# A change to a kernel

A Trainium2 kernel in raw Bass. Each change is traced through the code before it is run; then its result is given, and at the end why.

## The inputs

The reference program's inputs, by name, type and shape:

~~~text
x: float32 [6250, 256]
src: int32 [100000]
dst: int32 [100000]
L0_gnn_W1: float32 [6, 256, 256]
L0_gnn_b1: float32 [6, 256]
L0_gnn_g1: float32 [6, 256]
L0_gnn_be1: float32 [6, 256]
L0_gnn_W2: float32 [6, 256, 256]
L0_gnn_b2: float32 [6, 256]
L0_gnn_g2: float32 [6, 256]
L0_gnn_be2: float32 [6, 256]
L0_mix_kln_weight: float32 [8, 1, 32]
L0_mix_kln_bias: float32 [8, 1, 32]
L0_mix_vln_weight: float32 [8, 1, 32]
L0_mix_vln_bias: float32 [8, 1, 32]
L0_ffn_Wr: float32 [256, 8]
L0_ffn_br: float32 [8]
L0_ffn_W1: float32 [8, 256, 256]
L0_ffn_b1: float32 [8, 256]
L0_ffn_g1: float32 [8, 256]
L0_ffn_be1: float32 [8, 256]
L0_ffn_m1: float32 [8, 256]
L0_ffn_v1: float32 [8, 256]
L0_ffn_W2: float32 [8, 256, 256]
L0_ffn_b2: float32 [8, 256]
L0_ffn_g2: float32 [8, 256]
L0_ffn_be2: float32 [8, 256]
L0_ffn_m2: float32 [8, 256]
L0_ffn_v2: float32 [8, 256]
L0_ffn_Wo: float32 [8, 256, 256]
L0_ffn_bo: float32 [8, 256]
~~~

## The kernel

This version passes the check below. Parts that the changes do not touch are left out, as marked.

~~~python
import concourse.bass as bass
from concourse import mybir
from contextlib import ExitStack
P = 128
LANES = 16
def gps_layer(nc, N, E, x, src, dst, dst_next, base, gnn_w1, gnn_w2, gnn_par, mix_par, ffn_w, ffn_par, ffn_wr, ffn_br,
              ffn_bo, out):
    fp32, i32 = mybir.dt.float32, mybir.dt.int32
    bf16, i16, u8, f32r = mybir.dt.bfloat16, mybir.dt.int16, mybir.dt.uint8, mybir.dt.float32r
    ALU, ACT, AX = mybir.AluOpType, mybir.ActivationFunctionType, mybir.AxisListType
    D = gnn_w1.shape[3]
    FB = D // P
    L = gnn_w1.shape[0]
# ... lines 14 to 29 left out
    S = NC
    ST = ET // S
    GJ = 4
    QS = [0, 3, 6, 9]
# ... lines 34 to 40 left out
    N1 = S * G1
    GPS = len(QS)
    NGR = S * GPS
# ... lines 44 to 46 left out
    BP, BU = AT // BJ - 1, len(BUILDS)
    NBLD = S * BU
    BR = 3
    HB = [(0, 17), (17, 33), (33, 49)]
    BC = len(HB)
# ... lines 52 to 54 left out
    NBLK0 = NC * DU0
    QD = [0, 3, 6, 9, 12]
    N0 = N1 + (S - DU0) * GD
    NGR0 = NGR + (S - DU0) * len(QD)
    HALF0, MIX0, MIX_LAG = 2, 3, 3
    SETS = [(c, t0, t1) for c in range(NC) for t0, t1 in ((0, TA), (TA, CT))]
    CA = 4
    NAC = 3
    NL = 3
    PRE, NDG, W1G, W2A = 6, 74, 75, 3
# ... lines 65 to 70 left out
    assert all((b - a) * BW <= 512 for a, b in HB) and W1G > NDG and W1G + 2 * NC - 4 >= (S - 1) * G1 + QS[1] + 2
    assert W1G + 2 * NC - 2 < N1 and HN >= P
# ... lines 73 to 83 left out
    with ctx:
# ... lines 85 to 92 left out
        LD_AT = AC_AT + (NAC - 1) * AC_BYTES
# ... lines 94 to 112 left out
        assert 2 * QUAD_BYTES + AC_BYTES <= RB_AT and NT * UW <= RB_AT and len(Ac) == NAC
# ... lines 114 to 125 left out
        off_f, off_bad = temp(NBLD), temp(NBLD)
# ... lines 127 to 129 left out
        wide = temp(BR * BJ * NT * BW, bf16, 2).rearrange("p (i j n) -> p i j n", i=BR, j=BJ)
        assert place[0] <= YC_AT + YC_BYTES
        place[0] = YC_AT + YC_BYTES
        srcoh = temp(BR * BJ * P, bf16, 2).rearrange("p (i j n) -> p i j n", i=BR, j=BJ)
# ... lines 134 to 178 left out
        off_i = sb("off_i", [P, NBLD], i32)
        step_i = sb("step_i", [P, NBLD], i32)
# ... lines 181 to 189 left out
        par = sb("par", [P, L, 6, FB])
# ... lines 191 to 240 left out
        s_oh, s_gh, s_gl, s_mmq, s_ev, s_gt, s_add = (sem(f"s_{n}") for n in ("oh", "gh", "gl", "mmq", "ev", "gt", "add"))
        s_sh, s_sl, s_ac, s_dn, s_dad = (sem(f"s_{n}") for n in ("sh", "sl", "ac", "dn", "dad"))
        s_am, s_doh, s_dmm, s_aev = (sem(f"s_{n}") for n in ("am", "doh", "dmm", "aev"))
# ... lines 244 to 246 left out
        s_par, s_z1, s_z1e, s_bst, s_bn, s_bnsq, s_bnr, s_a1, s_z2, s_z2e = (
# ... lines 248 to 265 left out
        HALVES = 2 * NC
        W1_PARTS = HALVES + 1
        LAST_PART = (NC - 1) * CN + 2 * P
        LAND_USES = [(NBLK - k + NL - 1) // NL for k in range(NL)]
        LAND_USES0 = [(NBLK0 - k + NL - 1) // NL for k in range(NL)]
        def first_layer(l):
            return isinstance(l, int) and l == 0
        def units(l):
            return DU0 if first_layer(l) else S
        def quads(l):
            return N0 if first_layer(l) else N1
        def quads_before(l):
            return 0 if first_layer(l) else l * N1 + N0 - N1
        def groups_before(l):
            return 0 if first_layer(l) else l * NGR + NGR0 - NGR
        def blocks_before(l):
            return 0 if first_layer(l) else l * NBLK + NBLK0 - NBLK
        def tile_of(n):
            if n >= N1:
                u, q = divmod(n - N1, GD)
                return (DU0 + u) * ST + GS + q * GJ
            return n // G1 * ST + n % G1 * GJ
        def tiles(n):
            q, end, total = (n % G1, G1, GS) if n < N1 else ((n - N1) % GD, GD, AT)
# ... lines 290 to 292 left out
        SLOT_TILES = [sum(tiles(n) for n in range(q, N1, RQ)) for q in range(RQ)]
        GROUPS = [(u * G1 + a, u * G1 + b - 1) for u in range(S) for a, b in zip(QS, QS[1:] + [G1])]
        GROUPS += [(N1 + u * GD + a, N1 + u * GD + b - 1) for u in range(S - DU0) for a, b in zip(QD, QD[1:] + [GD])]
        GROUP_OF = [g for g, (a, b) in enumerate(GROUPS) for _ in range(a, b + 1)]
        def ends_group(n):
            return GROUP_OF[n] if 0 <= n < N0 and GROUPS[GROUP_OF[n]][1] == n else None
        CHUNKS = [4, 5, 6, 0, 1, 2, 3]
        def row_buffer(pos):
            return CHUNKS[pos % NRB] % NRB
# ... lines 302 to 305 left out
        def loaded(l, pos):
            i = row_buffer(pos)
            first = [p for p in range(NC) if row_buffer(p) == i]
            if first_layer(l):
                return (first.index(pos) + 1) * LANES
            later = [p for p in first if p >= NRB]
            return (len(first) + (l - 1) * len(later) + later.index(pos) + 1) * LANES
# ... lines 313 to 319 left out
        def halves_before(l):
            return range(0, 0 if first_layer(l) else PRE)
        def halves_at(l, n):
            if first_layer(l):
                j, m = n - N1 - HALF0, N0 - N1 - HALF0
                return range(j * 2 * NBLK0 // m, (j + 1) * 2 * NBLK0 // m) if j >= 0 else range(0)
            m = 2 * NBLK - PRE
            return range(PRE + min(n, NDG) * m // NDG, PRE + min(n + 1, NDG) * m // NDG)
        def set_at(n, lag):
            last = N0 - 1 - MIX_LAG - N1
            starts = [N1 + MIX0 + i * (last - MIX0) // (len(SETS) - 1) for i in range(len(SETS))]
            return starts.index(n - lag) if n - lag in starts else None
        def build_tiles(B):
            t, n = BUILDS[B % BU]
            return B // BU * AT + t, n
        def builds_at(n):
            return range(min(n, N1 - 1) * NBLD // (N1 - 1), min(n + 1, N1 - 1) * NBLD // (N1 - 1))
        def half_cols(c, h):
# ... lines 338 to 348 stand in the diff
            return bank[4 + g % 2]
        def build_bank(B, c):
            return bank[((0, 1, 6), (2, 3, 7))[B % 2][c]]
        PRODUCTS = ("p1", "p2", "p6", "p7", "p5", "p3", "p4")
        ACT_PARTS = ("p1", "c11", "c22", "c12", "c21")
        SUMS = ("c11", "v", "w", "c22", "u", "c12", "c21")
        READ_BY = {"p2": "c11", "p6": "v", "p7": "w", "p5": "u", "p3": "c12", "p4": "c21"}
        NSH = len(biased)
        FV0, FA0, FB0 = len(SUMS), CT, NSH
        def product(n, second, name):
            return (2 * n + second) * len(PRODUCTS) + PRODUCTS.index(name) + 1
        def product_bank(e, second, name):
            return bank[((2 * e + second) * len(PRODUCTS) + PRODUCTS.index(name)) % 4]
        def act_part(n, second, name):
            return (2 * n + second) * len(ACT_PARTS) + ACT_PARTS.index(name) + 1
        def summed(n, second, name):
            return (2 * n + second) * len(SUMS) + SUMS.index(name) + 1 + FV0
# ... lines 366 to 372 left out
        def _(sp):
# ... lines 374 to 394 left out
            def load_rows(l, pos):
                c = CHUNKS[pos]
                if pos >= NRB:
                    hold(sp, s_sl, l * NC + pos - NRB + 1)
                    if first_layer(l):
                        hold(sp, s_mv, (pos - NRB + 1) * 2 * N_MV)
                if not first_layer(l):
                    hold(sp, s_yd[c % NRB], stored(l, c + (NC - 1 - c) // NRB * NRB))
                sp.dma_start(Rb[row_buffer(pos)], y_t[:, c * CT:(c + 1) * CT, :]).then_inc(s_rl[row_buffer(pos)], LANES)
            def load_block(l, k):
                if k >= NL:
                    hold(sp, s_ac, 2 * blocks_before(l) + 2 * (k - NL) + 2)
                elif not first_layer(l):
                    hold(sp, s_ac, 2 * blocks_before(l))
                sp.dma_start(Land[k % NL].rearrange("p t w -> p (t w)"), adjacency[k % units(l), CHUNKS[k // units(l)]]
                             ).then_inc(s_ap[k % NL], LANES)
            def dense_loads(l):
                u = units(l)
                for k in range(NL, NC * u):
                    if k % u == (u + 2) // 2 and NRB <= k // u + 2 < NC:
                        load_rows(l, k // u + 2)
                    load_block(l, k)
            def stray_indices(l):
                if first_layer(l):
                    sp.wait_ge(s_flag, 1)
                strays = sp.value_load(flag[0:1, 0:1], min_val=0, max_val=ET * P)
                with sp.If(strays):
                    with sp.Fori(0, LG) as g:
# ... lines 423 to 429 stand in the diff
            for c in range(NC):
                if c + 2 < NC:
                    sp.wait_ge(s_xn, (c + 1) * CT)
                    sp.dma_start(xin[c % 2], x_t[:, (c + 2) * CT:(c + 3) * CT, :]).then_inc(s_x[c + 2], LANES)
                sp.wait_ge(s_zx, 2 * (c + 1))
                sp.dma_start(xn_cols[:, :, c * CN:(c + 1) * CN], Zt[:, :, c * CN:(c + 1) * CN]).then_inc(s_xt, LANES)
            sp.wait_ge(s_map, 4)
            sp.dma_start(src_rows, idx[:, :]).then_inc(s_sr, LANES)
            sp.wait_ge(s_sr, LANES)
            stray_indices(0)
            for i in range(2):
                sp.wait_ge(s_xs[i], (NC + 1 - i) // 2 * LANES)
            sp.wait_ge(s_fl[1], S // 2 * LANES)
            for pos in range(NRB):
                load_rows(0, pos)
# ... lines 445 to 452 left out
                for k in range(NL):
                    load_block(l, k)
                for c in range(NC):
                    store_rows(l, c)
                stray_indices(l)
                dense_loads(l)
            with sp.Fori(1, L - 1) as l:
                layer(l)
                load_weights(l)
            with sp.Fori(L - 1, L) as l:
                layer(l)
# ... lines 464 to 470 stand in the diff
                if c >= 2:
                    sp.wait_ge(s_ftr, (c - 1) * CT)
                sp.dma_start(mixin[c % 2], xn_cols[:, :, c * CN:(c + 1) * CN]).then_inc(s_mixin[c % 2], LANES)
                if c == 1:
                    for k in range(3):
                        for e in range(X):
                            sp.dma_start(We[:, k, e, :, :], ffn_w[k, e]).then_inc(s_wf, LANES)
            sp.wait_ge(s_logit, NC)
            sp.dma_start(bo_b, ffn_bo.partition_broadcast(P)).then_inc(s_bo, LANES)
            with sp.Fori(0, NC - 1) as c:
                sp.wait_ge(s_fa, FA0 + (c + 1) * X * CT)
# ... lines 482 to 490 left out
        def _(pool):
# ... lines 492 to 540 left out
            def gather(l, n):
                rows, s_rows, _ = gathered(l, n)
                turn = RQ0 if first_layer(l) else RQ
                if n >= turn:
                    hold(pool, s_mmq, quads_before(l) + n - turn + 1)
# ... lines 546 to 585 left out
            with pool.Fori(1, L) as l:
# ... lines 587 to 639 left out
        def _(pe):
# ... lines 641 to 654 left out
            def rows_of_h(l):
                for c in range(NC):
                    for m in range(YP):
                        parts = len(FIRST_ROWS) - 1
                        if c == 0 and 2 * m in FIRST_ROWS:
                            pe.wait_ge(s_h, (l - 1) * (NC - 1 + parts) + FIRST_ROWS.index(2 * m) + 1)
                        elif c > 0 and m == 0:
# ... lines 662 to 670 left out
            def quad(l, n):
                g, q = GROUP_OF[n], n % 2
                first, last_ = (n == e for e in GROUPS[g])
                pe.wait_ge(s_oh, quads_before(l) + n + 1)
                if first and g >= 2:
                    pe.wait_ge(s_add, groups_before(l) + g - 1)
                rows, s_rows, there = gathered(l, n)
                if first_layer(l):
                    pe.wait_ge(s_rows, there)
                else:
                    pe.wait_ge(s_gl, (l - 1) * N1 + n + 1)
                for j in range(tiles(n)):
                    start, stop = first and j == 0, last_ and j == tiles(n) - 1
                    if first_layer(l):
                        last = mm(group_bank(g)[:, 0:D], onehot[:, q, j, :].bitcast(fp32), rows[:, j, :],
                                  start=start, stop=stop)
                    else:
                        last = mm(group_bank(g)[:, 0:2 * D], onehot[:, q, j, :],
                                  Gsp[n % RQ][:, j, :, :].rearrange("p k f -> p (k f)"), start=start, stop=stop)
                last.then_inc(s_mmq, 1)
            def group_columns(l, g):
# ... lines 692 to 698 stand in the diff
                    with pe.Fori(0, LG) as g:
                        for j in range(EJ):
                            hold(pe, s_stray[j], (l * LG + g + 1) * LANES)
                        with pe.Fori(0, NT) as w:
                            n = (l * LG + g) * NT + w
                            pe.wait_ge(s_loh, n + 1)
                            for j in range(EJ):
                                last = mm(bank[7][:, 0:D], onehotL[:, j, :], stray_rows(l)[:, j, :],
                                          start=(j == 0), stop=(j == EJ - 1))
                            last.then_inc(s_lmm, 1)
                            pe.wait_ge(s_lev, n + 1)
                            for b in range(FB):
# ... lines 711 to 713 left out
            def build_adjacency(B):
                u, q, i = B // BU, B % BU, B % BR
                d = pe.value_load(step_i[0:1, B:B + 1], min_val=0, max_val=BW - 1) if q else None
                for c, (h0, h1) in enumerate(HB):
                    dest = build_bank(B, c)[:, 0:(h1 - h0) * BW]
                    if B >= 2:
                        pe.wait_ge(s_aev, (B - 2) * BC + c + 1)
                    t, n = build_tiles(B)
                    for j in range(n):
                        if c == 0:
                            pe.wait_ge(s_doh, 2 * (t + j + 1))
                        last = mm(dest, srcoh[:, i, j, :], wide[:, i, j, h0 * BW:h1 * BW],
                                  start=(j == 0), stop=(j == n - 1 and (n > 1 or not q)))
                        if q and j == 0:
                            k, e = (B - 1) % BR, build_tiles(B - 1)[1] - 1
                            first = mm(dest.rearrange("p (h w) -> p h w", w=BW)[:, :, 0], srcoh[:, k, e, :],
# ... lines 730 to 736 stand in the diff
                    pe.wait_ge(s_aev, NBLD * BC)
                    pe.wait_ge(s_mone, 2)
                c, t0, t1 = SETS[i]
                for t in range(t1 - t0):
                    for b in range(FB):
                        last = mm(bank[6 + b][:, 0:P + 1], mxc[i % 2][:, t, 1 + b * P:1 + (b + 1) * P],
                                  mxc[i % 2][:, t, b * (P + 1):(b + 1) * (P + 1)], start=(i == 0 and t == 0),
                                  stop=(i == len(SETS) - 1 and t == t1 - t0 - 1))
                last.then_inc(s_kv, 1)
            def mix_totals():
                pe.wait_ge(s_kvc, 5)
# ... lines 748 to 755 left out
            def dense_half(l, x_):
                k, h = x_ // 2, x_ % 2
                pos = k // units(l)
                if h == 0:
                    if k % units(l) == 0:
                        pe.wait_ge(s_sl, l * NC + pos + 1)
                    if k >= 2:
                        pe.wait_ge(s_dad, (blocks_before(l) + k - 1) * FB)
                pe.wait_ge(s_ac, 2 * blocks_before(l) + x_ + 1)
                for i in range(CA) if h == 0 else range(CA, CT):
                    for s in range(2):
# ... lines 767 to 773 stand in the diff
                if first_layer(l):
                    if i == 0:
                        pe.wait_ge(s_add, NGR0)
                elif i == W1_PARTS - 1:
                    pe.wait_ge(s_add, groups_before(l) + NGR)
                elif i == W1_PARTS - 2:
                    pe.wait_ge(s_add, groups_before(l) + NGR - 1)
                elif x_ == HALVES - 1:
                    pe.wait_ge(s_add, groups_before(l) + (S - 1) * GPS)
                elif h == 0:
                    pe.wait_ge(s_add, groups_before(l) + (c + 1) * GPS + 1)
                if i == 0:
                    pe.wait_ge(s_dad, blocks_before(l + 1) * FB)
                    hold(pe, s_w1, (l + 1) * LANES)
                if i >= 2:
                    last = max(k for k in range(i) if W1_ORDER[k][3] == h)
                    pe.wait_ge(s_z1e, l * W1_PARTS + last + 1)
                for fo in range(FB):
# ... lines 792 to 815 stand in the diff
                    if first_layer(l) and i == 1:
                        mix_totals()
            def w2_stage(l):
                hold(pe, s_w2, (l + 1) * LANES)
                for c in range(NC):
                    for h in range(2):
                        if c > 0 and h == 0 or c == 0 and h == 1:
                            pe.wait_ge(s_a1, l * (NC + 2) + c + FB + h + (c > 0))
                        n0, n1 = half_cols(c, h)
                        if c > 0:
                            pe.wait_ge(s_z2e, l * HALVES + 2 * c + h - 1)
                        for fo in range(FB):
                            for b in range(FB):
                                if c == h == fo == 0:
                                    pe.wait_ge(s_a1, l * (NC + 2) + b + 1)
                                last = mm(bank[2 * h + fo][:, 0:HN], W2[:, b, fo * P:(fo + 1) * P],
                                          Zt[:, b, n0:n1], start=(b == 0), stop=(b == FB - 1))
# ... lines 833 to 850 left out
            for l in range(1, L):
# ... lines 852 to 889 left out
            def hidden(c, e, second):
# ... lines 891 to 899 left out
                for i, name in enumerate(PRODUCTS):
# ... lines 901 to 910 left out
                    elif i > 4:
# ... lines 912 to 927 left out
            def ffn_step(c, e, final):
# ... lines 929 to 931 left out
                elif not final:
# ... lines 933 to 941 left out
        def _(act):
# ... lines 943 to 952 left out
                    last.then_inc(s_zx, 1)
            def affine(c, func, s, n0=0, n1=CN, each=False):
                for b in range(FB):
                    z = Zt[:, b, c * CN + n0:c * CN + n1]
                    last = af(z, z, func, bias=bsh[:, b:b + 1], scale=bsc[:, b:b + 1])
                    if each or b == FB - 1:
                        last.then_inc(s, 1)
            def rows_of_h():
                for a, b in zip(FIRST_ROWS, FIRST_ROWS[1:]):
                    affine(0, ACT.Relu, s_h, a * P, b * P)
                for c in range(1, NC):
# ... lines 964 to 970 stand in the diff
                    act.wait_ge(s_rc, ((l - 1) * NC + CHUNKS[pos] + 1) * YP)
                nc.scalar.copy(Ych[pos % 2][:, :, 0, :], Rb[row_buffer(pos)]).then_inc(s_sh, 1)
            def quad_high(l, n):
                rows, s_rows, there = gathered(l, n)
                act.wait_ge(s_rows, there)
                if n >= RQ:
                    act.wait_ge(s_mmq, quads_before(l) + n - RQ + 1)
                nc.scalar.copy(Gsp[n % RQ][:, 0:tiles(n), 0, :], rows[:, 0:tiles(n), :]).then_inc(s_gh, 1)
            def cast_half(l, x_):
                k, h = x_ // 2, x_ % 2
                if h == 0:
# ... lines 982 to 995 stand in the diff
                    last = nc.scalar.copy(Zt[:, fo, n0:n1], z1_bank(h, fo)[:, 0:n1 - n0])
                last.then_inc(s_z1e, 1)
            def bn_sqrt(n):
                act.wait_ge(s_bn, n * N_BN + FB)
                af(bsd[:, :], bmv[:, :, 1], ACT.Sqrt, bias=eps_bn[:, 0:1]).then_inc(s_bnsq, 1)
            def w2_stage(l, first):
                def evict(c):
                    for h in range(2):
                        n0, n1 = half_cols(c, h)
                        act.wait_ge(s_z2, (l * HALVES + 2 * c + h + 1) * FB)
                        for fo in range(FB):
                            if 2 * c + h == HALVES - 1:
                                act.wait_ge(s_bst, ((l + 1) * (W1_PARTS + HALVES) - 1) * FB + fo + 1)
                            last = nc.scalar.copy(Zt[:, fo, n0:n1], bank[2 * h + fo][:, 0:HN])
# ... lines 1010 to 1024 left out
                    act.wait_ge(s_bnr, 2 * l + 2)
            def mixing(i):
                act.wait_ge(s_mv, i * N_MV + 5)
                m = (SETS[i][2] - SETS[i][1]) * HEADS
                af(mh[:, 2, 0:m], mh[:, 1, 0:m], ACT.Sqrt, scale=1.0 / (HC - 1)).then_inc(s_msq, 1)
            def clear_block(u):
                if u >= 2:
                    act.wait_ge(s_fl[u % 2], u // 2 * LANES)
                nc.scalar.copy(Aclear[u % 2], zero[:, 0:1].broadcast_to([P, NT * UW // 4])).then_inc(s_am, 1)
            def move_adjacency(B):
                u, q = B // BU, B % BU
                w = BW if build_tiles(B)[1] == BJ else BWL
# ... lines 1037 to 1046 stand in the diff
                act.wait_ge(s_aev, (u + 1) * BU * BC)
                act.dma_start(adjacency[u].rearrange("c p w -> p c w"),
                              Abuf[u % 2].rearrange("p (c t) w -> p c (t w)", c=NC)).then_inc(s_fl[u % 2], LANES)
            def gather_stage(l):
                if first_layer(l):
                    clear_block(0)
                    for B in range(NBLD):
                        move_adjacency(B)
                        if B % BU == BU // 2 and B // BU + 1 < S:
# ... lines 1056 to 1062 stand in the diff
                    cast_half(l, x_)
                    if x_ % 2 and k % units(l) == 1 and k // units(l) + 1 < NC:
                        high_terms(l, k // units(l) + 1)
                high_terms(l, 0)
                if first_layer(l):
                    for n in range(N1, N0):
                        for x_ in halves_at(l, n):
                            half(x_)
                        if set_at(n, 1) is not None:
                            mixing(set_at(n, 1))
                else:
# ... lines 1074 to 1082 stand in the diff
                    evict_z1(l, i)
            def normalised(c):
                ln_sqrt(c)
                act.wait_ge(s_lsh, c + 1)
                if c >= 2:
                    act.wait_ge(s_tr, 2 * (c - 1))
                    act.wait_ge(s_xs[c % 2], c // 2 * LANES)
                for k in range(CT):
                    af(xn2[c % 2][:, k, :], xin[c % 2][:, k, :], ACT.Identity, bias=lsh[:, c % 2, k:k + 1],
                       scale=lsc[:, c % 2, k:k + 1]).then_inc(s_xn, 1)
                act.wait_ge(s_xn, (c + 1) * CT)
                act.dma_start(y_t[:, c * CT:(c + 1) * CT, :], xn2[c % 2]).then_inc(s_xs[c % 2], LANES)
# ... lines 1095 to 1109 left out
            for l in range(1, L):
# ... lines 1111 to 1114 left out
            w2_stage(L - 1, False)
# ... lines 1116 to 1158 left out
        def _(dve):
# ... lines 1160 to 1195 left out
            def low_terms(l, pos):
                dve.wait_ge(s_sh, l * NC + pos + 1)
                tt(Ych[pos % 2][:, :, 1, :], Rb[row_buffer(pos)], Ych[pos % 2][:, :, 0, :].bitcast(fp32),
                   ALU.subtract).then_inc(s_sl, 1)
            def quad_low(l, n):
                dve.wait_ge(s_gh, (l - 1) * N1 + n + 1)
                m = tiles(n)
                tt(Gsp[n % RQ][:, 0:m, 1, :], gathered(l, n)[0][:, 0:m, :], Gsp[n % RQ][:, 0:m, 0, :].bitcast(fp32),
                   ALU.subtract).then_inc(s_gl, 1)
            def one_hots(l, n):
                t = tile_of(n)
                if n >= 2:
                    dve.wait_ge(s_mmq, quads_before(l) + n - 1)
                for j in range(tiles(n)):
                    last = tsc(onehot[:, n % 2, j, :], iota[:, :], rel[:, t + j:t + j + 1], None, ALU.is_equal)
                last.then_inc(s_oh, 1)
# ... lines 1212 to 1218 stand in the diff
                    tsc(srcoh[:, i, j, :], iota16[:, 0:P], slo[:, t:t + 1], None, ALU.is_equal).then_inc(s_doh, 1)
                    tsc(wide[:, i, j, :], iota16[:, :], key[:, t:t + 1], None, ALU.is_equal).then_inc(s_doh, 1)
            def mix_ones():
                dve.wait_ge(s_fl[(S - 1) % 2], (S - 1) // 2 * LANES + LANES)
                for i in range(2):
                    V.tensor_copy(mxc[i][:, :, ::MW - 1], ones[:, 0:TA * 2].rearrange("p (t o) -> p t o", o=2)
                                  ).then_inc(s_mone, 1)
            def mix_set(i, second):
                c, t0, t1 = SETS[i]
                n, m = t1 - t0, (t1 - t0) * HEADS
                hv = lambda a: a.rearrange("p t (h c) -> p t h c", c=HC)
                mv = lambda k: mh[:, k, 0:m].rearrange("p (t h) -> p t h", h=HEADS)
# ... lines 1231 to 1263 left out
                step(stt(mvec, bv, float(N), mvec, ALU.mult, ALU.add))
                for b in range(FB):
                    m, f = kvacc[:, b, :], slice(b * P, (b + 1) * P)
                    step(tt(m, m, wv[:, f], ALU.mult))
                    step(stt(m, bv[:, f], mcol[:, 0, b:b + 1], m, ALU.mult, ALU.add))
                    step(tsc(m, m, mcol[:, 1, b:b + 1], None, ALU.mult))
                    step(stt(m, mvec[:, f], mcol[:, 2, b:b + 1], m, ALU.mult, ALU.add))
                    step(tt(m, m, headmask[:, :], ALU.mult))
                for b in range(FB):
                    last = tt(kvacc[:, b, :], kvacc[:, b, :], ident[:, :], ALU.add)
                last.then_inc(s_mm, 1)
# ... lines 1275 to 1281 stand in the diff
                    V.tensor_reduce(grow[:, g % 2, :], group_bank(g)[:, 0:2 * D].rearrange("p (k f) -> p f k", k=2),
                                    AX.X, ALU.add).then_inc(s_ev, 1)
# ... lines 1284 to 1290 stand in the diff
                    dve.wait_ge(s_dad, blocks_before(l) * FB + dense)
                win = Zt[:, :, ds(first, P)]
                tt(win, win, group_bank(g)[:, 0:D].rearrange("p (b w) -> p b w", b=FB),
                   ALU.add).then_inc(s_add, 1)
# ... lines 1295 to 1301 stand in the diff
                    if not (first_layer(l) and k == 0 and b == 0):
                        dve.wait_ge(s_dad, (blocks_before(l) + k) * FB + b)
                    win = Zt[:, b, ds(first, UW)]
                    tt(win, win, bank[2 * (k % 2) + b][:, 0:UW], ALU.add).then_inc(s_dad, 1)
            def part_stats(k, n0, n1):
                for b in range(FB):
                    V.bn_stats(bst[:, b, k, :], Zt[:, b, n0:min(n1, N)]).then_inc(s_bst, 1)
            def bank_stats(k, h, n, there, value):
                for b in range(FB):
                    dve.wait_ge(there, value + b + 1)
                    V.bn_stats(bst[:, b, k, :], z1_bank(h, b)[:, 0:n]).then_inc(s_bst, 1)
            def z1_stats(l, i):
                _, n0, n1, h = W1_ORDER[i]
                if i < W1_PARTS - 1:
# ... lines 1316 to 1322 stand in the diff
                    with dve.Fori(0, LG) as g:
                        with dve.Fori(0, NT) as w:
                            n = (l * LG + g) * NT + w
                            V.tensor_scalar(relL[:, :], rest[:, ds(g * EJ, EJ)], wstart[:, ds(w, 1)], None,
                                            ALU.subtract).then_inc(s_lr, 1)
                            dve.wait_ge(s_lr, n + 1)
                            V.tensor_tensor(onehotL, iota[:, :].unsqueeze(1).broadcast_to([P, EJ, P]),
                                            relL[:, :].unsqueeze(2).broadcast_to([P, EJ, P]),
                                            ALU.is_equal).then_inc(s_loh, 1)
                            dve.wait_ge(s_lmm, n + 1)
                            V.tensor_copy(grow[:, 0, :], bank[7][:, 0:D]).then_inc(s_lev, 1)
# ... lines 1334 to 1339 left out
            def gather_stage(l):
                dense = [0]
                def after_half(x_, groups):
                    if x_ % 2:
                        add_dense(l, x_ // 2, groups)
                        dense[0] += FB
                        if x_ // 2 % units(l) == 2 and x_ // 2 // units(l) + 1 < NC:
                            low_terms(l, x_ // 2 // units(l) + 1)
# ... lines 1348 to 1353 left out
                for n in range(quads(l)):
                    if first_layer(l) and n < N1:
                        for B in builds_at(n):
                            build_one_hots(B)
                    elif not first_layer(l):
# ... lines 1359 to 1361 left out
                    if ends_group(n - 1) is not None:
                        group_rows(l, ends_group(n - 1))
                    for x_ in halves_at(l, n - 1) if n > 0 else ():
                        after_half(x_, added)
                    if ends_group(n - 2) is not None:
                        add_group(l, ends_group(n - 2), dense[0])
                        added += 1
                    if n > 1 and w1_at(l, n - 2) is not None:
                        z1_stats(l, w1_at(l, n - 2))
                    if first_layer(l):
                        if n == N1:
                            low_terms(l, 0)
                        if set_at(n, 0) == 0:
                            mix_ones()
                        if set_at(n, 2) is not None:
                            mix_set(set_at(n, 2), True)
                        if set_at(n, 0) is not None:
                            mix_set(set_at(n, 0), False)
                g = GROUP_OF[quads(l) - 1]
                group_rows(l, g)
                for x_ in halves_at(l, quads(l) - 1):
                    after_half(x_, added)
                if g > added:
                    add_group(l, g - 1, dense[0])
                add_group(l, g, dense[0])
                one_hots(l + 1, 0)
                if first_layer(l):
                    mix_sums()
                for i in w1_rest(l):
                    z1_stats(l, i)
                    if first_layer(l) and i == 1:
                        mix_matrix()
            def bn_coefficients(l, second):
                n, o, parts = 2 * l + second, 3 * second, (W1_PARTS, HALVES)[second]
                hold(dve, s_bst, (l * (W1_PARTS + HALVES) + W1_PARTS + second * HALVES) * FB)
                step = steps(s_bn, n * N_BN, N_BN)
                for b in range(FB):
                    step(V.bn_aggr(bmv[:, b, :], bst[:, b, 0:parts, :].rearrange("p a s -> p (a s)")))
                step(tt(bmu[:, :], bmv[:, :, 0], parl[:, o, :], ALU.add))
                step(tt(bmu[:, :], parl[:, o, :], bmu[:, :], ALU.subtract))
                dve.wait_ge(s_bnsq, n + 1)
                step(V.reciprocal(brs[:, :], bsd[:, :]))
# ... lines 1404 to 1407 left out
            def w2_stage(l):
                bn_coefficients(l, 0)
                for c in range(NC):
                    for h in range(2):
# ... lines 1412 to 1414 left out
                        else:
                            bank_stats(2 * c + h, h, N - half_cols(c, h)[0], s_z2, (l * HALVES + 2 * c + h) * FB)
# ... lines 1417 to 1443 left out
            def group_windows():
# ... lines 1445 to 1450 left out
                for a, b, n in ((0, GS, GPS), (GS, ST, len(QD))):
                    m = (TG + [ST])[TG.index(a) + 1] - a
# ... lines 1453 to 1566 left out
            for l in range(1, L):
# ... lines 1568 to 1607 left out
            def hidden(n, e, second):
                dest = (h1T, h2T)[second]
                c11, c12, c21, c22 = (block_of(dest, i, h) for i in range(FB) for h in range(2))
                def plus(name, to, a, needs, product_):
                    dve.wait_ge(s_fh, product(n, second, product_))
                    if needs is None:
# ... lines 1614 to 1645 left out
def kernel(**inputs):
# ... lines 1647 to 1652 left out
    L = a["L0_gnn_W1"].shape[0]
    X = a["L0_ffn_W1"].shape[0]
    FB = D // P
# ... lines 1656 to 1697 left out
~~~

## The check

Each version is built for the chip and then run in the instruction-level simulator with its race detector on. The run must end, and the outputs must be finite and agree with the reference within bounds. A version can fail by a data race, a semaphore race, a deadlock, NaN or inf, wrong values, a read of memory that it has not written, or a refusal by the build. The simulator fills memory that was never written with NaN and refuses most reads of bytes that still belong to an earlier tile.

## Change 1, to the kernel above

~~~diff
--- before.py
+++ after.py
@@ -338,11 +338,32 @@
             return c * CN + h * HN, c * CN + (h + 1) * HN
         W1_ORDER = [(x_, *half_cols(x_ // 2, x_ % 2), x_ % 2) for x_ in (*range(HALVES - 2), HALVES - 1)]
         W1_ORDER += [(HALVES - 2, (NC - 1) * CN, LAST_PART, 0), (HALVES - 2, LAST_PART, (NC - 1) * CN + HN, 1)]
+        def w1_step(i):
+            return W1G + i + (i == W1_PARTS - 2)
         def w1_at(l, n):
-            i = n - W1G
-            return i if not first_layer(l) and 0 <= i < W1_PARTS - 1 else None
+            at_ = [w1_step(i) for i in range(W1_PARTS - 1)]
+            return at_.index(n) if not first_layer(l) and n in at_ else None
         def w1_rest(l):
             return range(0 if first_layer(l) else W1_PARTS - 1, W1_PARTS)
+        STEP_OF = {x_: n for n in range(N1) for x_ in halves_at(1, n)}
+        def dense_done(l, x_):
+            if first_layer(l):
+                return s_dn, x_ + 1
+            if x_ < PRE:
+                return s_dn, 2 * NBLK0 + (l - 1) * PRE + x_ + 1
+            return s_mmq, quads_before(l) + STEP_OF[x_] + 1
+        def columns_done(l, g):
+            if first_layer(l):
+                return s_gt, g + 1
+            if g == NGR - 1:
+                return s_gt, NGR0 + l
+            return s_mmq, quads_before(l) + GROUPS[g][1] + 2
+        def z1_done(l, i):
+            if first_layer(l):
+                return s_z1, (i + 1) * FB
+            if i == W1_PARTS - 1:
+                return s_z1, (W1_PARTS + l) * FB
+            return s_mmq, quads_before(l) + w1_step(i) + 1
         def pair_tiles(m):
             return 2 if m < YP - 1 else CT - 2 * (YP - 1)
         def group_bank(g):
@@ -423,7 +444,7 @@
                         sp.wait_ge(s_ladd, 1 + (l * LG + g) * NT)
                         sp.dma_start(idxL[:, :], src_rows[:, ds(g * EJ, EJ)]).then_inc(s_lix, LANES)
             def load_weights(l):
-                sp.wait_ge(s_z1, (l + 1) * W1_PARTS * FB)
+                sp.wait_ge(s_z1, (W1_PARTS + l) * FB)
                 sp.dma_start(W1[:, :, :], gnn_w1[ds(l + 1, 1)].rearrange("l p b f -> (l p) b f")).then_inc(s_w1, LANES)
                 sp.wait_ge(s_z2, (l + 1) * HALVES * FB)
                 sp.dma_start(W2[:, :, :], gnn_w2[ds(l + 1, 1)].rearrange("l p b f -> (l p) b f")).then_inc(s_w2, LANES)
@@ -464,7 +485,7 @@
             sp.wait_ge(s_sl, L * NC)
             sp.wait_ge(s_sh, L * NC)
             sp.wait_ge(s_mmq, quads_before(L))
-            sp.wait_ge(s_dn, 2 * blocks_before(L))
+            sp.wait_ge(s_dn, 2 * NBLK0 + (L - 1) * PRE)
             for c in range(NC):
                 sp.dma_start(Xrow[:, c * CT:(c + 1) * CT, :], x_t[:, c * CT:(c + 1) * CT, :]).then_inc(s_x[c], LANES)
             for c in range(NC):
@@ -692,7 +713,8 @@
                 pe.wait_ge(s_ev, groups_before(l) + g + 1)
                 for b in range(FB):
                     last = tr(group_bank(g)[:, b * P:(b + 1) * P], grow[:, g % 2, b * P:(b + 1) * P], ident[:, :])
-                last.then_inc(s_gt, 1)
+                if columns_done(l, g)[0] is s_gt:
+                    last.then_inc(s_gt, 1)
             def general_pass(l):
                 strays = pe.value_load(flag[0:1, 0:1], min_val=0, max_val=ET * P)
                 with pe.If(strays):
@@ -730,7 +752,7 @@
                                        wide[:, k, e, h0 * BW:h1 * BW].rearrange("p (h w) -> p h w", w=BW)[
                                            :, :, ds(d, 1)].rearrange("p h o -> p (h o)"), start=False, stop=(n == 1))
                             last = first if n == 1 else last
-                    last.then_inc(s_dmm, 1)
+                last.then_inc(s_dmm, 1)
             def mix_products(i):
                 pe.wait_ge(s_mv, (i + 1) * N_MV)
                 if i == 0:
@@ -767,7 +789,8 @@
                         for b in range(FB):
                             last = mm(bank[2 * (k % 2) + b][:, 0:UW], Ych[pos % 2][:, i, s, b * P:(b + 1) * P],
                                       Ac[x_ % NAC][:, i - CA * h, :], start=(i == 0 and s == 0), stop=(i == CT - 1 and s == 1))
-                last.then_inc(s_dn, 1)
+                if dense_done(l, x_)[0] is s_dn:
+                    last.then_inc(s_dn, 1)
             def w1_part(l, i):
                 x_, n0, n1, h = W1_ORDER[i]
                 c = x_ // 2
@@ -792,24 +815,29 @@
                     for b in range(FB):
                         last = mm(z1_bank(h, fo)[:, 0:n1 - n0], W1[:, b, fo * P:(fo + 1) * P], Zt[:, b, n0:n1],
                                   start=(b == 0), stop=(b == FB - 1))
-                    last.then_inc(s_z1, 1)
+                    if z1_done(l, i)[0] is s_z1:
+                        last.then_inc(s_z1, 1)
             def gather_stage(l):
                 general_pass(l)
                 for x_ in halves_before(l):
                     dense_half(l, x_)
                 for n in range(quads(l)):
-                    quad(l, n)
-                    if first_layer(l) and n < N1:
-                        for B in builds_at(n):
-                            build_adjacency(B)
+                    if first_layer(l):
+                        quad(l, n)
+                        if n < N1:
+                            for B in builds_at(n):
+                                build_adjacency(B)
                     for x_ in halves_at(l, n):
                         dense_half(l, x_)
                     if ends_group(n - 1) is not None:
                         group_columns(l, ends_group(n - 1))
-                    if first_layer(l) and set_at(n, MIX_LAG) is not None:
-                        mix_products(set_at(n, MIX_LAG))
-                    if w1_at(l, n) is not None:
-                        w1_part(l, w1_at(l, n))
+                    if first_layer(l):
+                        if set_at(n, MIX_LAG) is not None:
+                            mix_products(set_at(n, MIX_LAG))
+                    else:
+                        if w1_at(l, n) is not None:
+                            w1_part(l, w1_at(l, n))
+                        quad(l, n)
                 group_columns(l, GROUP_OF[quads(l) - 1])
                 for i in w1_rest(l):
                     w1_part(l, i)
@@ -964,7 +992,7 @@
                     affine(c, ACT.Relu, s_h)
             def high_terms(l, pos):
                 if pos >= 2:
-                    act.wait_ge(s_dn, 2 * blocks_before(l) + (pos - 1) * 2 * units(l))
+                    act.wait_ge(*dense_done(l, (pos - 1) * 2 * units(l) - 1))
                 if first_layer(l) or pos >= NRB:
                     act.wait_ge(s_rl[row_buffer(pos)], loaded(l, pos))
                 else:
@@ -982,14 +1010,14 @@
                     uses = 0 if first_layer(l) else (l - 1) * LAND_USES[k % NL] + LAND_USES0[k % NL]
                     act.wait_ge(s_ap[k % NL], (uses + k // NL + 1) * LANES)
                 if x_ >= NAC:
-                    act.wait_ge(s_dn, 2 * blocks_before(l) + x_ - NAC + 1)
+                    act.wait_ge(*dense_done(l, x_ - NAC))
                 if first_layer(l) and x_ == NAC - 1:
                     act.wait_ge(s_fl[(S - 1) % 2], (S - 1) // 2 * LANES + LANES)
                 t0, t1 = (0, CA) if h == 0 else (CA, CT)
                 nc.scalar.copy(Ac[x_ % NAC][:, 0:t1 - t0, :], Land[k % NL][:, t0:t1, :]).then_inc(s_ac, 1)
             def evict_z1(l, i):
                 _, n0, n1, h = W1_ORDER[i]
-                act.wait_ge(s_z1, (l * W1_PARTS + i + 1) * FB)
+                act.wait_ge(*z1_done(l, i))
                 for fo in range(FB):
                     if i == W1_PARTS - 1:
                         act.wait_ge(s_bst, (l * (W1_PARTS + HALVES) + i) * FB + fo + 1)
@@ -1037,10 +1065,10 @@
                 off = act.value_load(off_i[0:1, B:B + 1], min_val=0, max_val=UW - w)
                 if q == 0:
                     act.wait_ge(s_am, u + 1)
+                act.wait_ge(s_dmm, B + 1)
                 for c, (h0, h1) in enumerate(HB):
                     if q:
                         act.wait_ge(s_aev, (B - 1) * BC + c + 1)
-                    act.wait_ge(s_dmm, B * BC + c + 1)
                     nc.scalar.copy(Abuf[u % 2][:, h0:h1, ds(off, w)], build_bank(B, c)[:, 0:(h1 - h0) * BW].rearrange(
                         "p (h w) -> p h w", w=BW)[:, :, 0:w]).then_inc(s_aev, 1)
             def store_block(u):
@@ -1056,7 +1084,7 @@
                             clear_block(B // BU + 1)
                         if B % BU == BU - 1:
                             store_block(B // BU)
-                    act.wait_ge(s_dmm, NBLD * BC)
+                    act.wait_ge(s_dmm, NBLD)
                     act.wait_ge(s_doh, DT * 2)
                 def half(x_):
                     k = x_ // 2
@@ -1074,9 +1102,9 @@
                     for x_ in halves_before(l):
                         half(x_)
                     for n in range(N1):
-                        quad_high(l, n)
                         for x_ in halves_at(l, n):
                             half(x_)
+                        quad_high(l, n)
                         if n > 0 and w1_at(l, n - 1) is not None:
                             evict_z1(l, w1_at(l, n - 1))
                 for i in w1_rest(l):
@@ -1212,7 +1240,7 @@
             def build_one_hots(B):
                 i = B % BR
                 if B >= BR:
-                    dve.wait_ge(s_dmm, (B - BR + 2) * BC)
+                    dve.wait_ge(s_dmm, B - BR + 2)
                 first, n = build_tiles(B)
                 for j in range(n):
                     t = first + j
@@ -1275,7 +1303,7 @@
             def group_rows(l, g):
                 dve.wait_ge(s_mmq, quads_before(l) + GROUPS[g][1] + 1)
                 if g >= 2:
-                    dve.wait_ge(s_gt, groups_before(l) + g - 1)
+                    dve.wait_ge(*columns_done(l, g - 2))
                 if first_layer(l):
                     V.tensor_copy(grow[:, g % 2, :], group_bank(g)[:, 0:D]).then_inc(s_ev, 1)
                 else:
@@ -1284,7 +1312,7 @@
             def add_group(l, g, dense):
                 u, i = divmod(g, GPS) if g < NGR else (DU0 + (g - NGR) // len(QD), GPS + (g - NGR) % len(QD))
                 first = dve.value_load(gb_i[0:1, u, i:i + 1], min_val=0, max_val=N - 1)
-                dve.wait_ge(s_gt, groups_before(l) + g + 1)
+                dve.wait_ge(*columns_done(l, g))
                 if not (first_layer(l) and g == 0):
                     dve.wait_ge(s_add, groups_before(l) + g)
                 if dense or not first_layer(l):
@@ -1295,7 +1323,7 @@
             def add_dense(l, k, groups):
                 u = k % units(l)
                 first = dve.value_load(sb_i[0:1, u:u + 1], min_val=0, max_val=N - 1)
-                dve.wait_ge(s_dn, 2 * blocks_before(l) + 2 * k + 2)
+                dve.wait_ge(*dense_done(l, 2 * k + 1))
                 if groups or not first_layer(l):
                     dve.wait_ge(s_add, groups_before(l) + groups)
                 for b in range(FB):
@@ -1316,7 +1344,7 @@
                     dve.wait_ge(s_z1e, l * W1_PARTS + i + 1)
                     part_stats(i, n0, n1)
                 else:
-                    bank_stats(i, h, n1 - n0, s_z1, (l * W1_PARTS + i) * FB)
+                    bank_stats(i, h, n1 - n0, s_z1, z1_done(l, i)[1] - FB)
             def general_pass(l):
                 strays = dve.value_load(flag[0:1, 0:1], min_val=0, max_val=ET * P)
                 with dve.If(strays):
~~~

### Trace

1. The hunks, in order.
- `w1_step`, `w1_at`: W1 part 13 moves one step later. `STEP_OF`, `dense_done`, `columns_done` and `z1_done` choose between s_dn, s_gt, s_z1 and s_mmq.
- SP: the s_z1 threshold before the W1 load; the s_dn threshold before Xrow.
- PE `group_columns`: s_gt becomes conditional. `build_adjacency`: one s_dmm per build. `dense_half` and `w1_part`: conditional s_dn and s_z1.
- PE `gather_stage`: in later layers `quad` moves to the end of the step.
- ACT: waits in `high_terms`, `cast_half`, `evict_z1`; s_dmm counts in `move_adjacency` and after the builds; halves before `quad_high`.
- DVE: waits in `build_one_hots`, `group_rows`, `add_group`, `add_dense`; the `bank_stats` threshold.

2. Constants. CHUNKS has 7 entries, so NC = 7, and `S = NC` gives S = 7. HALVES = 14 and W1_PARTS = 15. W1G = 75. The assert `W1G + 2 * NC - 2 < N1` is 87 < 7*G1, so G1 >= 13. The assert `W1G + 2 * NC - 4 >= (S - 1) * G1 + QS[1] + 2` is 85 >= 6*G1 + 5, so G1 <= 13. Hence G1 = 13, N1 = 91, GPS = 4, NGR = 28 and NBLK is taken as NC*S = 49.

3. s_dmm. The increment now stands after the c loop, so build B leaves B+1. ACT waits `s_dmm, B + 1` before it reads the build's three banks. `build_one_hots(B)` waits B-BR+2, which for B = 3 is 2, so builds 0 and 1 are finished. Build 1 is the last reader of slot 0, through `(B - 1) % BR`. The end wait is NBLD. PE still waits s_aev of build B-2 per bank. The TensorE page has matmuls complete in program order, so one increment on the last covers the earlier ones. Closed.

4. Dense halves in later layers. There are 98 halves, 6 before the loop and 92 over 74 steps, so at most 2 per step. Does `s_mmq, quads_before(l) + STEP_OF[x_] + 1` cover the half? PE runs the halves of step n and then `quad(l, n)`, whose last matmul takes s_mmq to quads_before+n+1. In-order completion covers them. For x_ = 6 at step 0, ACT waits for half 3, which is below PRE and uses s_dn = 2*NBLK0 + (l-1)*6 + 4. The final s_dn total, 2*NBLK0 + (L-1)*PRE, matches SP.

5. Can the new order make a cycle? ACT casts half x_ at step n after half x_-3, which lies in step n-1 or earlier, so it needs at most quad n-1. `quad_high(n-1)` already precedes it. PE half x_ = 2k needs s_dad of block k-2, whose second half 2k-3 also lies in step n-1 or earlier. DVE adds it by step n. The DVE lines 1359 to 1361 are left out, but the s_gh needed there comes from ACT after its own step-n casts, which do not need quad n. No cycle shows.

6. Group columns. A group ending at e is transposed in PE step e+1 before quad e+1, whose increment gives quads_before+e+2, as `columns_done` says. Group 0 ends at 2: columns at step 3, value quads_before+4. DVE adds it in step 4. On s_add, a quad that starts group g waits only for the layer's first g-1 adds, and only from g = 2 on, so quad 3 does not wait for group 0's add. The last group, 27, ends at 90 and has no later quad; it takes s_gt to NGR0+l, one per layer. Closed.

7. s_z1. Layer 0 gives 15*2 = 30. Each later layer adds 2, by part 14 only. For l = 1 `z1_done` gives 32, and `load_weights(1)` waits (15+1)*2 = 32. `bank_stats` starts from 30 and waits 31 and 32. This agrees.

8. W1 steps. `w1_step(i)` is 75+i, so parts 0 to 12 fall on 75 to 87. Part 13 satisfies `i == W1_PARTS - 2` and falls on 75+13+1 = 89. PE's loop over `quads(l)` = 91 reaches n = 90, so PE issues part 13 at step 89, followed by quad 89. Its s_add wait is for 27 groups; group 26 ends at 86 and DVE adds it at step 88. PE is fine.

9. ACT's evict test is `w1_at(l, n - 1)` with n up to 90, so n = 90 yields step 89 and part 13. It waits for quads_before+90, given by quad 89. The eviction takes place.

10. DVE's test is `if n > 1 and w1_at(l, n - 2) is not None: z1_stats(...)`, inside `for n in range(quads(l))`. The largest n is 90, so n-2 ends at 88. Before the change part 13 sat on 75+13 = 88 and was met at n = 90. Now `w1_at(l, 88)` is None, because 88 is not in at_, and step 89 would need n = 91. Does anything after the loop pick it up? The printed tail runs `for i in w1_rest(l)`, which is `range(W1_PARTS - 1, W1_PARTS)`, part 14 alone. No lines are left out between the test and that tail. `z1_stats(l, 13)` is never issued for l >= 1.

11. Follow s_bst in layer 1. The base is 29*2 = 58. Parts 0 to 12 add 26, reaching 84; part 14's `bank_stats` adds 2, reaching 86. ACT's `evict_z1(1, 14)` waits for (29+14)*2 + 1 = 87 for fo = 0. DVE next runs `bn_coefficients(1, 0)`, with `hold(dve, s_bst, (29 + 15) * 2)` = 88. Only DVE's own statistics raise s_bst and the next ones stand behind that hold. ACT stays at 87 and DVE at 88.

12. Could another fault come first? Layer 0 keeps its quad order and its s_dn, s_gt and s_z1 counts, and only s_dmm changed there, closed in step 3. The moved waits before layer 1's tail are covered by PE order. Missing statistics for part 13 would also give wrong values, but the run cannot get past the hold. The forecast is a hang in layer 1, certain on every schedule.

Verdict before the run: it deadlocks (chance of passing: 3 in 100).

### Result

The version deadlocked.

~~~text
DeadlockException: Deadlock detected!
simulate(): machine quiescent with 49 timeline(s) still parked — deadlock:
  core 0 I-19758: parked on SemWait { wait: SyncWait { sync_type: semaphore, id: 200, ant_name: Some("s_a1"), wait_mode: sem_ge_imm, wait_value: Some(10), wait_reg: None }, receive_overhead_ns: 29 }
  core 0 I-3073: parked on SemWait { wait: SyncWait { sync_type: semaphore, id: 121, ant_name: Some("s_yd1"), wait_mode: sem_ge_reg, wait_value: None, wait_reg: Some("Pool_tmp_3070") }, receive_overhead_ns: 8 }
  core 0 I-37999: parked on SemWait { wait: SyncWait { sync_type: semaphore, id: 196, ant_name: Some("s_bst"), wait_mode: sem_ge_imm, wait_value: Some(87), wait_reg: None }, receive_overhead_ns: 8 }
[cut]
~~~

## Trying a fix

Steps 8 to 11 found it: `w1_step` puts part 13 on step 89, DVE's `n - 2` ends at 88, and `z1_stats(l, 13)` is lost. The message shows ACT's s_bst wait of 87, and PE's s_a1 wait of 10 behind it. The tail must supply these statistics.

~~~diff
--- before.py
+++ after.py
@@ -1416,4 +1416,7 @@
                 if first_layer(l):
                     mix_sums()
+                for n in range(quads(l) - 2, quads(l)):
+                    if w1_at(l, n) is not None:
+                        z1_stats(l, w1_at(l, n))
                 for i in w1_rest(l):
                     z1_stats(l, i)
~~~

The tail now visits steps 89 and 90, so part 13 adds two to s_bst after 84. Part 14 then reaches 87 and 88, which ACT and `bn_coefficients` await. ACT evicts part 13 without waiting for s_bst, so no new cycle shows. Layer 0 gets None and stays as it was. The risk is a race in the moved waits that the hang hid, or a left-out line that counts otherwise. Chance of passing: 85 in 100.

The patched version passed the check.

The pass confirms that the lost statistics were the only fault that the check finds; the patched version was not run on a chip. The patch cures it and keeps part 13 on step 89. The only wait that it brings is the one inside `z1_stats`, for ACT's `s_z1e`, but it puts these statistics behind the last groups' adds and `one_hots(l + 1, 0)`. They could also stand directly after the quad loop, before `group_rows(l, g)`, which no run tested.

## Why change 1 failed

The rule comes from the code: a wait needs increments that add up to its threshold, and a consumer that lags by two steps needs a trip or a tail for every producer step. Before the change part 13 stood on the last step that DVE's lagged test reaches. A chip running the same instructions would hang too, since nothing else printed raises s_bst before DVE's hold.

The trace in hindsight. The forecast was right, and for the real cause. Steps 10 and 11 decided it, and they hold: the lost call, then the count that falls short of both waits. Step 5 partly rested on left-out DVE lines, and step 2's NBLK of 49 was assumed. The patched version's pass settles step 5's doubt about a cycle in the new order as far as the simulator shows.

To carry over. When a produced part moves to a later step of a loop, check on every engine that follows with a lag that the lagged index still reaches that step before the loop ends, or that the tail issues it. Then count the semaphore the missing call would have raised.
